# A change to a kernel

A Trainium2 kernel in Tile for eight cores. Each change is traced through the code before it is run; then its result is given, and at the end why.

## The inputs

From the reference program:

~~~python
kernel_name = 'mk_seq_postln_d1_jaxref_r8_811099'
~~~

The reference program's inputs, by name, type and shape, before any split over the cores:

~~~text
L0_attn_x: bfloat16 [8, 512, 128]
L0_attn_proj_mat: bfloat16 [8, 128]
L0_attn_Wq: bfloat16 [128, 128]
L0_attn_bq: bfloat16 [128]
L0_attn_Wk: bfloat16 [128, 128]
L0_attn_bk: bfloat16 [128]
L0_attn_Wv: bfloat16 [128, 128]
L0_attn_bv: bfloat16 [128]
L0_attn_Wo: bfloat16 [128, 128]
L0_attn_bo: bfloat16 [128]
L0_ffn_W1: bfloat16 [8, 128, 512]
L0_ffn_b1: bfloat16 [8, 512]
L0_ffn_W2: bfloat16 [8, 512, 128]
L0_ffn_b2: bfloat16 [8, 128]
L0_ffn_Wr: bfloat16 [128, 8]
L0_ffn_br: bfloat16 [8]
~~~

## The kernel

This version passes the check below.

~~~python
import contextlib
import math
import concourse.bass as bass
import concourse.tile as tile
from concourse import mybir
F32 = mybir.dt.float32
F16 = mybir.dt.float16
BF16 = mybir.dt.bfloat16
I16 = mybir.dt.int16
ALU = mybir.AluOpType
ACTF = mybir.ActivationFunctionType
ENG = mybir.EngineType
MAGIC = 12582912.0
TURN = 65536.0
P_SCALE = 4096.0
Q_SCALE = TURN / (2.0 * math.pi * math.sqrt(8.0)) / P_SCALE
EPS = 1e-5
def input_shard_spec():
    return {"L0_attn_x": (("core_a", "core_b", "hbm"), None, None)}
def kernel(tc, ins, outs):
    nc = tc.nc
    out = outs[0]
    I = {k.split("_", 1)[1]: v for k, v in ins.items()}
    groups = [list(range(8))]
    es = contextlib.ExitStack()
    with es:
        cp = es.enter_context(tc.sbuf_pool(name="const", bufs=1))
        fp = es.enter_context(tc.sbuf_pool(name="feat", bufs=3))
        wp = es.enter_context(tc.sbuf_pool(name="work", bufs=2))
        hp = es.enter_context(tc.sbuf_pool(name="hid", bufs=8))
        pf = es.enter_context(tc.psum_pool(name="pf", bufs=2))
        kpools = contextlib.ExitStack()
        pk = kpools.enter_context(tc.psum_pool(name="pk", bufs=2))
        psm = kpools.enter_context(tc.psum_pool(name="pks", bufs=1))
        x_sb = cp.tile([128, 4, 128], BF16, name="x_sb")
        nc.sync.dma_start(out=x_sb[:], in_=I["attn_x"][0].rearrange("(p t) d -> p t d", t=4))
        w_sb = cp.tile([128, 4, 128], BF16, name="w_sb")
        nc.scalar.dma_start(out=w_sb[:, 0, :], in_=I["attn_Wk"][:, :])
        prep = cp.tile([64, 128], BF16, name="prep")
        nc.sync.dma_start(out=prep[:], in_=I["attn_proj_mat"][:, :].unsqueeze(0).broadcast_to([8, 8, 128]))
        nc.scalar.preload_act_table_set("silu_and_others")
        ident = cp.tile([128, 128], BF16, name="ident")
        nc.gpsimd.memset(ident[:], 1.0)
        nc.gpsimd.affine_select(out=ident[:], in_=ident[:], pattern=[[-1, 128]], compare_op=ALU.is_equal, fill=0.0, base=0, channel_multiplier=1)
        rows = cp.tile([1, 4, 128], BF16, name="rows")
        nc.gpsimd.dma_start(out=rows[:, 0, :], in_=I["attn_bk"][:].unsqueeze(0))
        mask = cp.tile([64, 8], F32, name="mask")
        nc.gpsimd.memset(mask[:], P_SCALE)
        nc.gpsimd.affine_select(out=mask[:], in_=mask[:], pattern=[[-8, 8]], compare_op=ALU.is_ge, fill=0.0, base=0, channel_multiplier=1)
        nc.gpsimd.affine_select(out=mask[:], in_=mask[:], pattern=[[8, 8]], compare_op=ALU.is_ge, fill=0.0, base=7, channel_multiplier=-1)
        for i, n in ((2, "attn_bv"), (1, "attn_bq"), (3, "attn_bo")):
            nc.gpsimd.dma_start(out=rows[:, i, :], in_=I[n][:].unsqueeze(0))
        for i, n in ((1, "attn_Wv"), (2, "attn_Wq"), (3, "attn_Wo")):
            nc.sync.dma_start(out=w_sb[:, i, :], in_=I[n][:, :])
        w1 = cp.tile([128, 8, 512], BF16, name="w1")
        w1r = cp.tile([127, 8, 512], BF16, name="w1r")
        w2 = cp.tile([128, 8, 4, 128], BF16, name="w2")
        b2 = cp.tile([8, 128], BF16, name="b2")
        wr = cp.tile([128, 8], BF16, name="wr")
        wr16 = cp.tile([128, 8], F16, name="wr16")
        wrr = cp.tile([128, 8], BF16, name="wrr")
        nc.gpsimd.memset(wrr[:], 0.0)
        nc.sync.dma_start(out=wr[0:127], in_=I["ffn_Wr"][0:127, :])
        nc.sync.dma_start(out=wr[127:128], in_=I["ffn_br"][:].unsqueeze(0))
        nc.sync.dma_start(out=wrr[0:127], in_=I["ffn_Wr"][127:128, :].broadcast_to([127, 8]))
        nc.sync.dma_start(out=w1[0:127], in_=I["ffn_W1"][:, 0:127, :].rearrange("e d h -> d e h"))
        nc.sync.dma_start(out=w1r[:], in_=I["ffn_W1"][:, 127, :].unsqueeze(0).broadcast_to([127, 8, 512]))
        nc.sync.dma_start(out=w1[127:128], in_=I["ffn_b1"][:, :].unsqueeze(0))
        nc.sync.dma_start(out=w2[:], in_=I["ffn_W2"][:, :, :].rearrange("e (p c) d -> p e c d", c=4))
        nc.sync.dma_start(out=b2[:], in_=I["ffn_b2"][:, :])
        kT = cp.tile([65, 2, 512], F16, name="kT")
        qT = cp.tile([65, 2, 512], F16, name="qT")
        bdp = cp.tile([65, 8, 128], BF16, name="bdp")
        ones = cp.tile([1, 512], BF16, name="ones")
        nc.vector.memset(bdp[64:65], MAGIC)
        nc.vector.memset(ones[:], 1.0)
        nc.vector.memset(kT[64:65], 1.0)
        nc.gpsimd.memset(qT[64:65], 1.0)
        mhalf = cp.tile([128, 128], F16, name="mhalf")
        nc.gpsimd.memset(mhalf[:], -0.5)
        pw = cp.tile([128, 1], F32, name="pw")
        nc.gpsimd.memset(pw[:], -0.5)
        x1T = cp.tile([128, 4, 128], F16, name="x1T")
        nc.gpsimd.memset(x1T[:], 1.0)
        kvpad = cp.tile([128, 2, 4, 4, 32], F16, name="kvpad")
        nc.gpsimd.memset(kvpad[:].rearrange("p a b c d -> p (a b c d)"), 0.0)
        ident16 = cp.tile([128, 128], F16, name="ident16")
        nc.gpsimd.tensor_copy(out=ident16[:], in_=ident[:])
        xT = cp.tile([128, 4, 128], BF16, name="xT")
        wT = cp.tile([128, 4, 128], BF16, name="wT")
        xTf = xT[:].rearrange("p t q -> p (t q)")
        v_sb = cp.tile([128, 4, 128], F16, name="v_sb")
        m8 = cp.tile([128, 4, 8], F32, name="m8")
        sin_s = 2.0 * math.pi / TURN
        half_s = math.pi / TURN
        def sines(ps, n, s_out, u_out, sq):
            w = ps[:].bitcast(I16).rearrange("p (n two) -> p n two", two=2)[:, :, 0]
            hs = wp.tile([128, 1024], F16, name="hs", tag="hs", bufs=4)
            nc.scalar.activation(hs[:, 0:n], w, ACTF.Sin, scale=half_s)
            nc.scalar.activation(s_out, w, ACTF.Sin, scale=sin_s)
            sq.tensor_tensor(out=u_out, in0=hs[:, 0:n], in1=hs[:, 0:n], op=ALU.mult)
        def new_feat():
            return fp.tile([128, 2048], F16, name="fs", tag="fs"), fp.tile([128, 2048], F16, name="fu", tag="fu")
        def project(tgt, wi, ri, lo, hi, first, pool, tag):
            n = hi - lo
            for a in range(2):
                ps = pool.tile([64, 512], F32, name="pj", tag=tag)
                nc.tensor.matmul(ps[:, 0:n], wT[:, wi, 64 * a : 64 * a + 64], xTf[:, lo:hi], start=True, stop=False)
                nc.tensor.matmul(ps[:, 0:n], rows[:, ri, 64 * a : 64 * a + 64], ones[:, 0:n], start=False, stop=True)
                if first and a == 0:
                    nc.scalar.activation(tgt[0:64, a, lo:hi], ps[:, 0:n], ACTF.Copy, scale=Q_SCALE)
                else:
                    nc.vector.tensor_scalar(out=tgt[0:64, a, lo:hi], in0=ps[:, 0:n], scalar1=Q_SCALE, scalar2=None, op0=ALU.mult)
        with tc.manual_schedule(engines={ENG.PE, ENG.Activation}):
            pt = psm.tile([128, 4, 128], BF16, name="pt", tag="misc")
            for t in range(4):
                nc.tensor.transpose(pt[:, t, :], x_sb[:, t, :], ident[:])
            pt2 = psm.tile([128, 4, 128], BF16, name="pt2", tag="kv")
            nc.tensor.transpose(pt2[:, 0, :], w_sb[:, 0, :], ident[:])
            nc.vector.tensor_copy(out=xT[:, 0:1, :], in_=pt[:, 0:1, :])
            nc.scalar.copy(out=wT[:, 0, :], in_=pt2[:, 0, :])
            for j in range(8):
                if j % 3 != 2:
                    nc.vector.tensor_scalar(out=bdp[0:64, j, :], in0=prep[:], scalar1=mask[:, j : j + 1], scalar2=None, op0=ALU.mult)
                else:
                    nc.scalar.activation(bdp[0:64, j, :], prep[:], ACTF.Copy, scale=mask[:, j : j + 1])
            project(kT, 0, 0, 0, 128, True, pk, "kf")
            nc.vector.tensor_copy(out=xT[:, 1:4, :], in_=pt[:, 1:4, :])
            KF = [new_feat() for _ in range(3)]
            KF.append(None)
            def kmm(ps, t, a, hh):
                nc.tensor.matmul(ps, kT[:, a, 128 * t : 128 * t + 128], bdp[:, 4 * hh : 4 * hh + 4, :], start=True, stop=True)
            def kunit(u):
                ps = pk.tile([128, 1024], F32, name="ps", tag="kf")
                for hh in range(2):
                    kmm(ps[:, 512 * hh : 512 * hh + 512], u // 2, u % 2, hh)
                return ps
            def ksines(u, ps):
                if u // 2 == 3 and u % 2 == 0:
                    KF[3] = new_feat()
                sl = slice(1024 * (u % 2), 1024 * (u % 2) + 1024)
                sines(ps, 1024, KF[u // 2][0][:, sl], KF[u // 2][1][:, sl], nc.vector)
            u0 = []
            for hh in range(2):
                ps = pf.tile([128, 512], F32, name="psf", tag="f")
                kmm(ps[:], 0, 0, hh)
                u0.append(ps)
            KP = {1: kunit(1)}
            for hh in range(2):
                sl = slice(512 * hh, 512 * hh + 512)
                sines(u0[hh], 512, KF[0][0][:, sl], KF[0][1][:, sl], nc.vector)
            for i in (1, 2, 3):
                nc.tensor.transpose(pt2[:, i, :], w_sb[:, i, :], ident[:])
            nc.vector.tensor_copy(out=wT[:, 1:4, :], in_=pt2[:, 1:4, :])
            project(kT, 0, 0, 128, 512, False, pf, "f")
            KP[2] = kunit(2)
            ksines(1, KP[1])
            pv = psm.tile([128, 4, 128], F32, name="pv", tag="misc")
            for t in range(4):
                nc.tensor.matmul(pv[:, t, :], xT[:, t, :], wT[:, 1, :], start=True, stop=False, skip_group_check=True)
                nc.tensor.matmul(pv[:, t, :], ones[:, 0:128], rows[:, 2, :], start=False, stop=True, skip_group_check=True)
            nc.vector.tensor_copy(out=v_sb[:], in_=pv[:])
            kv = psm.tile([128, 2, 128], F32, name="kv", tag="kv")
            warm = psm.tile([128, 512], F32, name="warm", tag="misc")
            def kvmm(u):
                t, a = u // 2, u % 2
                if a == 0:
                    nc.tensor.matmul(kv[:, 0, :], mhalf[:], v_sb[:, t, :], start=(t == 0), stop=False, skip_group_check=True)
                for h in range(8 * a, 8 * a + 8):
                    for c, f in ((0, KF[t][1]), (1, KF[t][0])):
                        nc.tensor.matmul(kv[:, c, 8 * h : 8 * h + 8], f[:, 128 * h : 128 * h + 128], v_sb[:, t, 8 * h : 8 * h + 8],
                                         start=False, stop=(u == 7 or u == 6), skip_group_check=True)
            def qmm(t, q):
                ps = pf.tile([128, 512], F32, name="psf", tag="f")
                for j in range(4):
                    nc.tensor.matmul(ps[:, 128 * j : 128 * j + 128], bdp[:, 4 * (q % 2) + j, :], qT[:, q // 2, 128 * t : 128 * t + 128], start=True, stop=True)
                return ps
            F = [None] * 4
            P = {}
            for u in range(8):
                if u >= 1 and u + 2 < 8:
                    KP[u + 2] = kunit(u + 2)
                if u >= 1 and u + 1 < 8:
                    ksines(u + 1, KP[u + 1])
                if u == 2:
                    project(qT, 2, 1, 0, 512, False, pf, "f")
                if u == 6:
                    for q in range(2):
                        P[0, q] = qmm(0, q)
                if u >= 3:
                    for k in range(3):
                        nc.tensor.matmul(warm[:], mhalf[:], KF[u // 2][0][:, 1024 * (u % 2) : 1024 * (u % 2) + 512], start=True, stop=True)
                kvmm(u)
        nc.vector.tensor_tensor(out=wr16[:], in0=wr[:], in1=wrr[:], op=ALU.subtract)
        for e in range(0, 8, 2):
            nc.vector.tensor_tensor(out=w1[0:127, e : e + 2], in0=w1[0:127, e : e + 2], in1=w1r[:, e : e + 2], op=ALU.subtract)
        kvc = cp.tile([128, 128], F16, name="kvc")
        for c, sc in ((0, 4.0 / 128), (1, 1.0 / 128)):
            dst = bass.AP(tensor=kvpad[:].tensor, offset=kvpad[:, c, 0, 0, 0:8].offset, ap=[kvpad[:].ap[0], [128, 4], [40, 4], [1, 8]])
            nc.vector.tensor_scalar(out=dst, in0=kv[:, c, :].rearrange("p (g j d) -> p g j d", g=4, j=4), scalar1=sc, scalar2=None, op0=ALU.mult)
        nc.vector.tensor_scalar(out=kvc[:], in0=kv[:, 0, :], scalar1=4.0 / 128, scalar2=None, op0=ALU.mult)
        kpools.close()
        pz_pool = es.enter_context(tc.psum_pool(name="pz", bufs=2))
        pe_pool = es.enter_context(tc.psum_pool(name="pe", bufs=2))
        psa = es.enter_context(tc.psum_pool(name="psa", bufs=1))
        def qsines(t, q):
            sl = slice(512 * q, 512 * q + 512)
            sines(P[t, q], 512, F[t][0][:, sl], F[t][1][:, sl], nc.vector if t < 2 else nc.gpsimd)
        def ln_stats(src):
            st = wp.tile([128, 6], F32, name="st")
            mv = wp.tile([128, 2], F32, name="mv")
            rs = wp.tile([128, 1], F32, name="rs")
            nc.vector.bn_stats(out=st[:], in_=src)
            nc.vector.bn_aggr(out=mv[:], in_=st[:])
            nc.gpsimd.tensor_scalar(out=rs[:], in0=mv[:, 1:2], scalar1=EPS, scalar2=None, op0=ALU.add)
            nc.gpsimd.tensor_tensor(out=rs[:], in0=rs[:], in1=pw[:], op=ALU.pow)
            return mv, rs
        def ln_apply(dst, src, mv, rs):
            nc.vector.tensor_scalar(out=dst, in0=src, scalar1=mv[:, 0:1], scalar2=rs[:], op0=ALU.subtract, op1=ALU.mult)
        X1, R, RT = {}, {}, {}
        def attend(t):
            fs, fu = F[t]
            po = psa.tile([128, 128], F32, name="po", tag="att")
            for j in range(4):
                for c, f in ((0, fu), (1, fs)):
                    for g in range(4):
                        h = 4 * g + j
                        nc.tensor.matmul(po[32 * g : 32 * g + 32, :], kvpad[:, c, g, j, :], f[:, 128 * h : 128 * h + 128],
                                         start=(j == 0 and c == 0), stop=False, skip_group_check=True)
            for g in range(4):
                nc.tensor.matmul(po[32 * g : 32 * g + 32, :], kvc[:, 32 * g : 32 * g + 32], mhalf[:], start=False, stop=True, skip_group_check=True)
            yield
            oT = wp.tile([128, 128], F16, name="oT")
            nc.vector.tensor_copy(out=oT[:], in_=po[:])
            py = psa.tile([128, 128], F32, name="py", tag="att")
            nc.tensor.matmul(py[:], xT[:, t, :], ident[:], start=True, stop=False)
            nc.tensor.matmul(py[:], ones[:, 0:128], rows[:, 3, :], start=False, stop=False)
            nc.tensor.matmul(py[:], oT[:], wT[:, 3, :], start=False, stop=True)
            yield
            mv, rs = ln_stats(py[:])
            yield
            yield
            x1 = wp.tile([128, 128], F16, name="x1", bufs=3)
            X1[t] = x1
            ln_apply(x1[:], py[:], mv, rs)
            pT = psa.tile([128, 128], F16, name="pT", tag="att")
            nc.tensor.transpose(pT[:], x1[:], ident16[:])
            yield
            nc.vector.tensor_copy(out=x1T[0:127, t, :], in_=pT[0:127, :])
            pl = psa.tile([128, 8], F32, name="pl", tag="att")
            nc.tensor.matmul(pl[:], x1T[:, t, :], wr16[:], start=True, stop=True)
            yield
            lg = wp.tile([128, 8], F32, name="lg")
            nc.vector.tensor_copy(out=lg[:], in_=pl[:])
            nc.vector.max(out=m8[:, t, :], in_=lg[:])
            nb = wp.tile([128, 1], F32, name="nb")
            nc.vector.tensor_scalar(out=nb[:], in0=m8[:, t, 0:1], scalar1=m8[:, t, 1:2], scalar2=-0.5, op0=ALU.add, op1=ALU.mult)
            th = wp.tile([128, 8], F32, name="th")
            nc.scalar.activation(th[:], lg[:], ACTF.Tanh, bias=nb[:])
            mk = wp.tile([128, 8], F32, name="mk")
            nc.vector.tensor_scalar(out=mk[:], in0=lg[:], scalar1=m8[:, t, 1:2], scalar2=0.5, op0=ALU.is_ge, op1=ALU.mult)
            yield
            r = wp.tile([128, 8], F16, name="r")
            R[t] = r
            nc.vector.scalar_tensor_tensor(out=r[:], in0=th[:], scalar=1.0, in1=mk[:], op0=ALU.add, op1=ALU.mult)
            prT = psa.tile([8, 128], F16, name="prT", tag="att")
            nc.tensor.transpose(prT[:], r[:], ident16[:])
            yield
            rT = wp.tile([8, 128], F16, name="rT")
            RT[t] = rT
            nc.vector.tensor_copy(out=rT[:], in_=prT[:])
            yield
        PZ, HT, PE_, SC = {}, {}, {}, {}
        def w1mm(t, e):
            pz = pz_pool.tile([128, 512], F32, name="pz", tag="pz")
            for c in range(4):
                lw = w1[:, e, :].rearrange("p (h c) -> p c h", c=4)[:, c, :]
                nc.tensor.matmul(pz[:, 128 * c : 128 * c + 128], lw, x1T[:, t, :], start=True, stop=True)
            PZ[t, e] = pz
        def relu(t, e):
            ht = hp.tile([128, 4, 128], BF16, name="ht", tag="ht")
            if e % 2 == 0 and not (t > 1 and e == 4):
                nc.vector.tensor_scalar(out=ht[:].rearrange("p a b -> p (a b)"), in0=PZ[t, e][:], scalar1=0.0, scalar2=None, op0=ALU.max)
            else:
                nc.scalar.activation(ht[:].rearrange("p a b -> p (a b)"), PZ[t, e][:], ACTF.Relu)
            HT[t, e] = ht
        def w2mm(t, e):
            if e % 4 == 0:
                PE_[t, e // 4] = pe_pool.tile([128, 4, 128], F32, name="pe", tag="pe")
            for c in range(4):
                nc.tensor.matmul(PE_[t, e // 4][:, e % 4, :], HT[t, e][:, c, :], w2[:, e, c, :], start=(c == 0), stop=(c == 3), skip_group_check=True)
        def weigh(t, half):
            sc = wp.tile([128, 4, 128], BF16, name="sc", tag="sc", bufs=3)
            nc.vector.tensor_tensor(out=sc[:], in0=PE_[t, half][:], in1=R[t][:, 4 * half : 4 * half + 4].unsqueeze(2).broadcast_to([128, 4, 128]), op=ALU.mult)
            SC[t, half] = sc
        def finish(t):
            weigh(t, 1)
            py = psa.tile([128, 128], F32, name="py2", tag="fin")
            nc.tensor.matmul(py[:], ident16[:], X1[t][:], start=True, stop=False)
            nc.tensor.matmul(py[:], RT[t][:], b2[:], start=False, stop=False)
            for e4 in range(4):
                nc.tensor.matmul(py[:], ident[:], SC[t, 0][:, e4, :], start=False, stop=False)
            yield
            for e4 in range(4):
                nc.tensor.matmul(py[:], ident[:], SC[t, 1][:, e4, :], start=False, stop=(e4 == 3))
            yield
            mv, rs = ln_stats(py[:])
            yield
            yield
            y = wp.tile([128, 128], BF16, name="y")
            ln_apply(y[:], py[:], mv, rs)
            every = cp.tile([128, 8, 128], BF16, name=f"every{t}")
            with tc.collective(replica_groups=groups, shared_outs=[every[:]], sems=1) as cc:
                (recv,) = cc.sems
                inc = cc.remote_dma_broadcast_einops(every[:], y[:], remote_sem=recv, repeat="R p f -> S p R f")
                cc.wait_inc(recv, inc, acquire=[every[:]])
            nc.sync.dma_start(out=out[:, :, :].rearrange("r (p t) d -> p t r d", t=4)[:, t], in_=every[:])
            yield
        def go(gen):
            if gen is not None:
                next(gen, None)
        def keep_warm(t, q):
            pw_ = psa.tile([128, 512], F32, name="warmq", tag="fin")
            for k in range(2):
                nc.tensor.matmul(pw_[:], mhalf[:], F[t][0][:, 512 * q : 512 * q + 512], start=True, stop=True)
        with tc.manual_schedule(engines={ENG.PE, ENG.Activation, ENG.DVE}):
            F[0] = new_feat()
            F[1] = new_feat()
            att = {0: attend(0)}
            for q in range(4):
                qsines(0, q)
                P[(0, q + 2) if q < 2 else (1, q - 2)] = qmm(0, q + 2) if q < 2 else qmm(1, q - 2)
                keep_warm(0, q)
            go(att[0])
            for q in range(4):
                go(att[0])
                qsines(1, q)
                if q < 2:
                    P[1, q + 2] = qmm(1, q + 2)
                elif q == 2:
                    F[2] = new_feat()
                    P[2, 0] = qmm(2, 0)
                if q < 2:
                    keep_warm(1, q)
            go(att[0])
            w1mm(0, 0)
            go(att[0])
            P[2, 1] = qmm(2, 1)
            qsines(2, 0)
            fin = None
            for t in range(4):
                if t < 3:
                    att[t + 1] = attend(t + 1)
                nxt = att.get(t + 1)
                f_next = t + 2 if t < 2 else None
                for i in range(8):
                    if i < 7:
                        w1mm(t, i + 1)
                    elif t < 3:
                        w1mm(t + 1, 0)
                    relu(t, i)
                    if i == 0 or (t == 0 and i == 1):
                        go(att[t])
                    if f_next and i in (0, 2, 4):
                        qsines(f_next, i // 2 + 1)
                    if f_next and i in (0, 2):
                        P[f_next, i // 2 + 2] = qmm(f_next, i // 2 + 2)
                    if t == 0 and i == 4:
                        F[3] = new_feat()
                        P[3, 0] = qmm(3, 0)
                    if t == 0 and i == 6:
                        qsines(3, 0)
                        P[3, 1] = qmm(3, 1)
                    if i > 0:
                        w2mm(t, i - 1)
                    elif t > 0:
                        w2mm(t - 1, 7)
                    if i in (1, 2, 3, 4, 5):
                        go(fin)
                    go(nxt)
                    if i == 5:
                        weigh(t, 0)
                fin = finish(t)
            w2mm(3, 7)
            for _ in range(5):
                go(fin)
~~~

## The check

Each version is built for the chip and then run in the instruction-level simulator with its race detector on. The run must end, and the outputs must be finite and agree with the reference within bounds. A version can fail by a data race, a semaphore race, a deadlock, NaN or inf, wrong values, a read of memory that it has not written, or a refusal by the build. The simulator fills memory that was never written with NaN and refuses most reads of bytes that still belong to an earlier tile. Tile gives a tile its slot at its first write; tiles of one tag take their slots in the order in which the code first writes them, while other ready work may be reordered; a deadlock over slots is found when the kernel is built.

## Change 1, to the kernel above

~~~diff
--- before.py
+++ after.py
@@ -15,6 +15,23 @@
 P_SCALE = 4096.0
 Q_SCALE = TURN / (2.0 * math.pi * math.sqrt(8.0)) / P_SCALE
 EPS = 1e-5
+ORDER = """
+sh00:A sh01:A sq00:D ss00:A sq01:G ss01:A ps02:P wm00:P sh02:A ps03:P wm01:P sh03:A sq02:D ss02:A sq03:D ss03:A ps12:P wm02:P
+sh12:A ps10:P po0:P sh10:A sq12:D wm03:P ss12:A sq10:D ss10:A oT0:D ps11:P py0:P wm12:P sh11:A bn0:D ps13:P ag0:D wm10:P ss11:A
+sq11:D ad0:G pw0:G sh13:A wm11:P ps23:P ss13:A lg0:D sq13:G m80:D x10:D sh23:A mk0:D ps21:P nb0:D pT0:P wm13:P th0:A sq23:D x1T0:A
+po1:P sh21:A r0:D ss23:A rB00:P sq21:D rB01:P ss21:A oT1:D ps22:P xr00:D py1:P prT0:P sh22:A ps32:P xr01:D w100:P rT0:A w102:P
+ss22:A sq22:G re00:D res0:P w105:P re02:A ps20:P bn1:D w200:P re05:A ag1:D w107:P ad1:G w101:P sh20:A pw1:G re07:D w205:P re01:A
+w104:P sq20:G w202:P lg1:D re04:D ss20:A w103:P w106:P sh32:A w207:P m81:D x11:D w201:P re03:A nb1:D po2:P sq32:G mk1:D re06:D
+th1:A ss32:A w203:P r1:D oT2:D w206:P w204:P py2:P pT1:P b20:D rB10:P bn2:D x1T1:A rB11:P a20:D ag2:D ps30:P xr10:D d20:G ad2:G
+ps31:P p20:G sh30:A prT1:P xr11:D w111:P pw2:G rT1:A w113:P ss30:A re11:D w116:P sq30:G re13:A ps33:P y0:D w112:P re16:A lg2:D
+w114:P m82:D x12:D res1:P sh33:A w213:P re14:D w216:P re12:A w115:P sq33:G mk2:D pT2:P nb2:D w214:P sh31:A re15:D w117:P x1T2:A
+w110:P th2:A re17:D w212:P sq31:G ss31:A w215:P w211:P re10:A r2:D rB20:P ss33:A rB21:P xr20:D w210:P w217:P po3:P xr21:D b21:D
+w123:P oT3:D w126:P a21:D re23:A w124:P d21:G re26:D py3:P p21:G prT2:P re24:A w125:P bn3:D rT2:A w120:P y1:D re25:A w121:P ag3:D
+re20:D res2:P ad3:G w224:P re21:A pw3:G w122:P w225:P re22:D w127:P w221:P re27:A w226:P lg3:D m83:D w223:P x13:D w220:P nb3:D
+mk3:D pT3:P w222:P th3:A x1T3:D w227:P r3:D rB31:P b22:D prT3:P rB30:P a22:D xr31:D rT3:A d22:G p22:G xr30:D w136:P w134:P re36:A
+y2:D w130:P re34:D res3:P re30:A w131:P w236:P re31:D w132:P w137:P re32:A w234:P re37:D w135:P w231:P re35:A w133:P w237:P re33:D
+w230:P w232:P w235:P w233:P b23:D a23:D d23:G p23:G y3:D
+"""
 def input_shard_spec():
     return {"L0_attn_x": (("core_a", "core_b", "hbm"), None, None)}
 def kernel(tc, ins, outs):
@@ -57,40 +74,43 @@
         w2 = cp.tile([128, 8, 4, 128], BF16, name="w2")
         b2 = cp.tile([8, 128], BF16, name="b2")
         wr = cp.tile([128, 8], BF16, name="wr")
-        wr16 = cp.tile([128, 8], F16, name="wr16")
-        wrr = cp.tile([128, 8], BF16, name="wrr")
-        nc.gpsimd.memset(wrr[:], 0.0)
-        nc.sync.dma_start(out=wr[0:127], in_=I["ffn_Wr"][0:127, :])
-        nc.sync.dma_start(out=wr[127:128], in_=I["ffn_br"][:].unsqueeze(0))
-        nc.sync.dma_start(out=wrr[0:127], in_=I["ffn_Wr"][127:128, :].broadcast_to([127, 8]))
+        nc.sync.dma_start(out=wr[:], in_=I["ffn_Wr"][:, :])
+        brb = cp.tile([128, 8], BF16, name="brb")
+        nc.sync.dma_start(out=brb[:], in_=I["ffn_br"][:].unsqueeze(0).broadcast_to([128, 8]))
+        bocol = cp.tile([128, 1], BF16, name="bocol")
+        nc.gpsimd.dma_start(out=bocol[:], in_=I["attn_bo"][:].unsqueeze(1), allow_slow_non_contiguous=True)
         nc.sync.dma_start(out=w1[0:127], in_=I["ffn_W1"][:, 0:127, :].rearrange("e d h -> d e h"))
         nc.sync.dma_start(out=w1r[:], in_=I["ffn_W1"][:, 127, :].unsqueeze(0).broadcast_to([127, 8, 512]))
         nc.sync.dma_start(out=w1[127:128], in_=I["ffn_b1"][:, :].unsqueeze(0))
         nc.sync.dma_start(out=w2[:], in_=I["ffn_W2"][:, :, :].rearrange("e (p c) d -> p e c d", c=4))
         nc.sync.dma_start(out=b2[:], in_=I["ffn_b2"][:, :])
-        kT = cp.tile([65, 2, 512], F16, name="kT")
-        qT = cp.tile([65, 2, 512], F16, name="qT")
-        bdp = cp.tile([65, 8, 128], BF16, name="bdp")
+        kT = cp.tile([128, 2, 512], F16, name="kT")
+        qT = cp.tile([128, 2, 512], F16, name="qT")
+        bdp = cp.tile([128, 8, 128], BF16, name="bdp")
         ones = cp.tile([1, 512], BF16, name="ones")
-        nc.vector.memset(bdp[64:65], MAGIC)
+        nc.vector.memset(bdp[64:128], MAGIC / 64)
         nc.vector.memset(ones[:], 1.0)
-        nc.vector.memset(kT[64:65], 1.0)
-        nc.gpsimd.memset(qT[64:65], 1.0)
+        nc.vector.memset(kT[64:128], 1.0)
+        nc.gpsimd.memset(qT[64:128], 1.0)
         mhalf = cp.tile([128, 128], F16, name="mhalf")
         nc.gpsimd.memset(mhalf[:], -0.5)
         pw = cp.tile([128, 1], F32, name="pw")
         nc.gpsimd.memset(pw[:], -0.5)
-        x1T = cp.tile([128, 4, 128], F16, name="x1T")
-        nc.gpsimd.memset(x1T[:], 1.0)
+        x1t = cp.tile([128, 4, 128], F16, name="x1t")
+        nc.gpsimd.memset(x1t[:], 1.0)
         kvpad = cp.tile([128, 2, 4, 4, 32], F16, name="kvpad")
         nc.gpsimd.memset(kvpad[:].rearrange("p a b c d -> p (a b c d)"), 0.0)
-        ident16 = cp.tile([128, 128], F16, name="ident16")
-        nc.gpsimd.tensor_copy(out=ident16[:], in_=ident[:])
+        cen = cp.tile([128, 128], BF16, name="cen")
+        nc.gpsimd.tensor_scalar(out=cen[:], in0=ident[:], scalar1=-1.0 / 128, scalar2=None, op0=ALU.add)
+        xin = cp.tile([128, 136], F16, name="xin")
+        nc.gpsimd.tensor_copy(out=xin[:, 0:128], in_=ident[:])
+        ident16 = xin[:, 0:128]
+        woT = cp.tile([128, 136], F16, name="woT")
+        bo16 = cp.tile([1, 136], F16, name="bo16")
         xT = cp.tile([128, 4, 128], BF16, name="xT")
         wT = cp.tile([128, 4, 128], BF16, name="wT")
         xTf = xT[:].rearrange("p t q -> p (t q)")
         v_sb = cp.tile([128, 4, 128], F16, name="v_sb")
-        m8 = cp.tile([128, 4, 8], F32, name="m8")
         sin_s = 2.0 * math.pi / TURN
         half_s = math.pi / TURN
         def sines(ps, n, s_out, u_out, sq):
@@ -151,7 +171,8 @@
                 sines(u0[hh], 512, KF[0][0][:, sl], KF[0][1][:, sl], nc.vector)
             for i in (1, 2, 3):
                 nc.tensor.transpose(pt2[:, i, :], w_sb[:, i, :], ident[:])
-            nc.vector.tensor_copy(out=wT[:, 1:4, :], in_=pt2[:, 1:4, :])
+            nc.vector.tensor_copy(out=wT[:, 1:3, :], in_=pt2[:, 1:3, :])
+            nc.vector.tensor_copy(out=woT[:, 0:128], in_=pt2[:, 3, :])
             project(kT, 0, 0, 128, 512, False, pf, "f")
             KP[2] = kunit(2)
             ksines(1, KP[1])
@@ -160,8 +181,12 @@
                 nc.tensor.matmul(pv[:, t, :], xT[:, t, :], wT[:, 1, :], start=True, stop=False, skip_group_check=True)
                 nc.tensor.matmul(pv[:, t, :], ones[:, 0:128], rows[:, 2, :], start=False, stop=True, skip_group_check=True)
             nc.vector.tensor_copy(out=v_sb[:], in_=pv[:])
+            pw3 = psm.tile([128, 24], F32, name="pw3", tag="misc")
+            nc.tensor.matmul(pw3[:, 0:8], cen[:], wr[:], start=True, stop=True)
+            nc.vector.tensor_copy(out=xin[:, 128:136], in_=pw3[:, 0:8])
+            pw4 = psm.tile([128, 24], F32, name="pw4", tag="misc")
+            nc.vector.tensor_copy(out=bo16[:, 0:128], in_=rows[:, 3, :])
             kv = psm.tile([128, 2, 128], F32, name="kv", tag="kv")
-            warm = psm.tile([128, 512], F32, name="warm", tag="misc")
             def kvmm(u):
                 t, a = u // 2, u % 2
                 if a == 0:
@@ -170,12 +195,16 @@
                     for c, f in ((0, KF[t][1]), (1, KF[t][0])):
                         nc.tensor.matmul(kv[:, c, 8 * h : 8 * h + 8], f[:, 128 * h : 128 * h + 128], v_sb[:, t, 8 * h : 8 * h + 8],
                                          start=False, stop=(u == 7 or u == 6), skip_group_check=True)
+            def router_fold():
+                nc.tensor.matmul(pw4[:, 0:8], w_sb[:, 3, :], xin[:, 128:136], start=True, stop=True)
+                nc.tensor.matmul(pw4[0:1, 8:16], bocol[:], xin[:, 128:136], start=True, stop=True)
+                nc.vector.tensor_copy(out=woT[:, 128:136], in_=pw4[:, 0:8])
+                nc.vector.tensor_copy(out=bo16[:, 128:136], in_=pw4[0:1, 8:16])
             def qmm(t, q):
                 ps = pf.tile([128, 512], F32, name="psf", tag="f")
                 for j in range(4):
                     nc.tensor.matmul(ps[:, 128 * j : 128 * j + 128], bdp[:, 4 * (q % 2) + j, :], qT[:, q // 2, 128 * t : 128 * t + 128], start=True, stop=True)
                 return ps
-            F = [None] * 4
             P = {}
             for u in range(8):
                 if u >= 1 and u + 2 < 8:
@@ -187,11 +216,12 @@
                 if u == 6:
                     for q in range(2):
                         P[0, q] = qmm(0, q)
+                if u == 2:
+                    router_fold()
+                    warm = psm.tile([128, 512], F32, name="warm", tag="misc")
                 if u >= 3:
-                    for k in range(3):
-                        nc.tensor.matmul(warm[:], mhalf[:], KF[u // 2][0][:, 1024 * (u % 2) : 1024 * (u % 2) + 512], start=True, stop=True)
+                    nc.tensor.matmul(warm[:], mhalf[:], KF[u // 2][0][:, 1024 * (u % 2) : 1024 * (u % 2) + 512], start=True, stop=True)
                 kvmm(u)
-        nc.vector.tensor_tensor(out=wr16[:], in0=wr[:], in1=wrr[:], op=ALU.subtract)
         for e in range(0, 8, 2):
             nc.vector.tensor_tensor(out=w1[0:127, e : e + 2], in0=w1[0:127, e : e + 2], in1=w1r[:, e : e + 2], op=ALU.subtract)
         kvc = cp.tile([128, 128], F16, name="kvc")
@@ -200,187 +230,183 @@
             nc.vector.tensor_scalar(out=dst, in0=kv[:, c, :].rearrange("p (g j d) -> p g j d", g=4, j=4), scalar1=sc, scalar2=None, op0=ALU.mult)
         nc.vector.tensor_scalar(out=kvc[:], in0=kv[:, 0, :], scalar1=4.0 / 128, scalar2=None, op0=ALU.mult)
         kpools.close()
-        pz_pool = es.enter_context(tc.psum_pool(name="pz", bufs=2))
-        pe_pool = es.enter_context(tc.psum_pool(name="pe", bufs=2))
-        psa = es.enter_context(tc.psum_pool(name="psa", bufs=1))
-        def qsines(t, q):
-            sl = slice(512 * q, 512 * q + 512)
-            sines(P[t, q], 512, F[t][0][:, sl], F[t][1][:, sl], nc.vector if t < 2 else nc.gpsimd)
-        def ln_stats(src):
-            st = wp.tile([128, 6], F32, name="st")
-            mv = wp.tile([128, 2], F32, name="mv")
-            rs = wp.tile([128, 1], F32, name="rs")
-            nc.vector.bn_stats(out=st[:], in_=src)
-            nc.vector.bn_aggr(out=mv[:], in_=st[:])
-            nc.gpsimd.tensor_scalar(out=rs[:], in0=mv[:, 1:2], scalar1=EPS, scalar2=None, op0=ALU.add)
-            nc.gpsimd.tensor_tensor(out=rs[:], in0=rs[:], in1=pw[:], op=ALU.pow)
-            return mv, rs
-        def ln_apply(dst, src, mv, rs):
-            nc.vector.tensor_scalar(out=dst, in0=src, scalar1=mv[:, 0:1], scalar2=rs[:], op0=ALU.subtract, op1=ALU.mult)
-        X1, R, RT = {}, {}, {}
-        def attend(t):
-            fs, fu = F[t]
-            po = psa.tile([128, 128], F32, name="po", tag="att")
+        pz_pool = es.enter_context(tc.psum_pool(name="pz", bufs=3))
+        patt = es.enter_context(tc.psum_pool(name="patt", bufs=2))
+        pacc = es.enter_context(tc.psum_pool(name="pacc", bufs=1))
+        T = {}
+        OPS = {}
+        def op(f):
+            OPS[f.__name__] = f
+            return f
+        def fkey(t):
+            if ("fs", t) not in T:
+                T["fs", t], T["fu", t] = new_feat()
+            return T["fs", t], T["fu", t]
+        def phase(t, q):
+            w = T["ps", t, q][:].bitcast(I16).rearrange("p (n two) -> p n two", two=2)[:, :, 0]
+            return w, slice(512 * q, 512 * q + 512)
+        @op
+        def ps(e, t, q):
+            T["ps", t, q] = qmm(t, q)
+        @op
+        def sh(e, t, q):
+            T["hs", t, q] = wp.tile([128, 512], F16, name="hs5", tag="hs5", bufs=5)
+            nc.scalar.activation(T["hs", t, q][:], phase(t, q)[0], ACTF.Sin, scale=half_s)
+        @op
+        def ss(e, t, q):
+            w, sl = phase(t, q)
+            nc.scalar.activation(fkey(t)[0][:, sl], w, ACTF.Sin, scale=sin_s)
+        @op
+        def sq(e, t, q):
+            e.tensor_tensor(out=fkey(t)[1][:, 512 * q : 512 * q + 512], in0=T["hs", t, q][:], in1=T["hs", t, q][:], op=ALU.mult)
+        @op
+        def wm(e, t, q):
+            pw_ = pz_pool.tile([128, 512], F32, name="warmq", tag="pz")
+            nc.tensor.matmul(pw_[:], mhalf[:], fkey(t)[0][:, 512 * q : 512 * q + 512], start=True, stop=True)
+        def copy(e, out, in_):
+            if e is nc.scalar:
+                e.copy(out=out, in_=in_)
+            else:
+                e.tensor_copy(out=out, in_=in_)
+        @op
+        def po(e, t):
+            fs, fu = fkey(t)
+            p = T["po", t] = patt.tile([128, 128], F32, name="po", tag="att")
             for j in range(4):
                 for c, f in ((0, fu), (1, fs)):
                     for g in range(4):
                         h = 4 * g + j
-                        nc.tensor.matmul(po[32 * g : 32 * g + 32, :], kvpad[:, c, g, j, :], f[:, 128 * h : 128 * h + 128],
+                        nc.tensor.matmul(p[32 * g : 32 * g + 32, :], kvpad[:, c, g, j, :], f[:, 128 * h : 128 * h + 128],
                                          start=(j == 0 and c == 0), stop=False, skip_group_check=True)
             for g in range(4):
-                nc.tensor.matmul(po[32 * g : 32 * g + 32, :], kvc[:, 32 * g : 32 * g + 32], mhalf[:], start=False, stop=True, skip_group_check=True)
-            yield
-            oT = wp.tile([128, 128], F16, name="oT")
-            nc.vector.tensor_copy(out=oT[:], in_=po[:])
-            py = psa.tile([128, 128], F32, name="py", tag="att")
-            nc.tensor.matmul(py[:], xT[:, t, :], ident[:], start=True, stop=False)
-            nc.tensor.matmul(py[:], ones[:, 0:128], rows[:, 3, :], start=False, stop=False)
-            nc.tensor.matmul(py[:], oT[:], wT[:, 3, :], start=False, stop=True)
-            yield
-            mv, rs = ln_stats(py[:])
-            yield
-            yield
-            x1 = wp.tile([128, 128], F16, name="x1", bufs=3)
-            X1[t] = x1
-            ln_apply(x1[:], py[:], mv, rs)
-            pT = psa.tile([128, 128], F16, name="pT", tag="att")
-            nc.tensor.transpose(pT[:], x1[:], ident16[:])
-            yield
-            nc.vector.tensor_copy(out=x1T[0:127, t, :], in_=pT[0:127, :])
-            pl = psa.tile([128, 8], F32, name="pl", tag="att")
-            nc.tensor.matmul(pl[:], x1T[:, t, :], wr16[:], start=True, stop=True)
-            yield
-            lg = wp.tile([128, 8], F32, name="lg")
-            nc.vector.tensor_copy(out=lg[:], in_=pl[:])
-            nc.vector.max(out=m8[:, t, :], in_=lg[:])
-            nb = wp.tile([128, 1], F32, name="nb")
-            nc.vector.tensor_scalar(out=nb[:], in0=m8[:, t, 0:1], scalar1=m8[:, t, 1:2], scalar2=-0.5, op0=ALU.add, op1=ALU.mult)
-            th = wp.tile([128, 8], F32, name="th")
-            nc.scalar.activation(th[:], lg[:], ACTF.Tanh, bias=nb[:])
-            mk = wp.tile([128, 8], F32, name="mk")
-            nc.vector.tensor_scalar(out=mk[:], in0=lg[:], scalar1=m8[:, t, 1:2], scalar2=0.5, op0=ALU.is_ge, op1=ALU.mult)
-            yield
-            r = wp.tile([128, 8], F16, name="r")
-            R[t] = r
-            nc.vector.scalar_tensor_tensor(out=r[:], in0=th[:], scalar=1.0, in1=mk[:], op0=ALU.add, op1=ALU.mult)
-            prT = psa.tile([8, 128], F16, name="prT", tag="att")
-            nc.tensor.transpose(prT[:], r[:], ident16[:])
-            yield
-            rT = wp.tile([8, 128], F16, name="rT")
-            RT[t] = rT
-            nc.vector.tensor_copy(out=rT[:], in_=prT[:])
-            yield
-        PZ, HT, PE_, SC = {}, {}, {}, {}
-        def w1mm(t, e):
-            pz = pz_pool.tile([128, 512], F32, name="pz", tag="pz")
+                nc.tensor.matmul(p[32 * g : 32 * g + 32, :], kvc[:, 32 * g : 32 * g + 32], mhalf[:], start=False, stop=True, skip_group_check=True)
+        @op
+        def oT(e, t):
+            T["oT", t] = wp.tile([128, 128], F16, name="oT")
+            copy(e, T["oT", t][:], T["po", t][:])
+        @op
+        def py(e, t):
+            p = T["py", t] = patt.tile([128, 136], F32, name="py", tag="att")
+            nc.tensor.matmul(p[:], xT[:, t, :], xin[:], start=True, stop=False)
+            nc.tensor.matmul(p[:], ones[:, 0:128], bo16[:], start=False, stop=False)
+            nc.tensor.matmul(p[:], T["oT", t][:], woT[:], start=False, stop=True)
+        def bn_(t, k, src):
+            T["st", t, k] = wp.tile([128, 6], F32, name="st")
+            nc.vector.bn_stats(out=T["st", t, k][:], in_=src)
+        def ag_(t, k):
+            T["mv", t, k] = wp.tile([128, 2], F32, name="mv", bufs=4)
+            nc.vector.bn_aggr(out=T["mv", t, k][:], in_=T["st", t, k][:])
+        def ad_(t, k):
+            T["rs", t, k] = wp.tile([128, 1], F32, name="rs", bufs=4)
+            nc.gpsimd.tensor_scalar(out=T["rs", t, k][:], in0=T["mv", t, k][:, 1:2], scalar1=EPS, scalar2=None, op0=ALU.add)
+        def pw_(t, k):
+            nc.gpsimd.tensor_tensor(out=T["rs", t, k][:], in0=T["rs", t, k][:], in1=pw[:], op=ALU.pow)
+        def norm(t, k, dst, src):
+            nc.vector.tensor_scalar(out=dst, in0=src, scalar1=T["mv", t, k][:, 0:1], scalar2=T["rs", t, k][:], op0=ALU.subtract, op1=ALU.mult)
+        OPS["bn"] = lambda e, t: bn_(t, 0, T["py", t][:, 0:128])
+        OPS["ag"] = lambda e, t: ag_(t, 0)
+        OPS["ad"] = lambda e, t: ad_(t, 0)
+        OPS["pw"] = lambda e, t: pw_(t, 0)
+        OPS["b2"] = lambda e, t: bn_(t, 1, T["acc", t][:])
+        OPS["a2"] = lambda e, t: ag_(t, 1)
+        OPS["d2"] = lambda e, t: ad_(t, 1)
+        OPS["p2"] = lambda e, t: pw_(t, 1)
+        @op
+        def lg(e, t):
+            T["lg", t] = wp.tile([128, 8], F32, name="lg")
+            nc.vector.scalar_tensor_tensor(out=T["lg", t][:], in0=T["py", t][:, 128:136], scalar=T["rs", t, 0][:], in1=brb[:], op0=ALU.mult, op1=ALU.add)
+        @op
+        def x1(e, t):
+            T["x1", t] = wp.tile([128, 128], F16, name="x1", bufs=3)
+            norm(t, 0, T["x1", t][:], T["py", t][:, 0:128])
+        @op
+        def pT(e, t):
+            T["pT", t] = patt.tile([128, 128], F16, name="pT", tag="att")
+            nc.tensor.transpose(T["pT", t][:], T["x1", t][:], ident16)
+        @op
+        def x1T(e, t):
+            copy(e, x1t[0:127, t, :], T["pT", t][0:127, :])
+        @op
+        def m8(e, t):
+            T["m8", t] = wp.tile([128, 8], F32, name="m8")
+            nc.vector.max(out=T["m8", t][:], in_=T["lg", t][:])
+        @op
+        def nb(e, t):
+            T["nb", t] = wp.tile([128, 1], F32, name="nb")
+            m = T["m8", t]
+            nc.vector.tensor_scalar(out=T["nb", t][:], in0=m[:, 0:1], scalar1=m[:, 1:2], scalar2=-0.5, op0=ALU.add, op1=ALU.mult)
+        @op
+        def mk(e, t):
+            T["mk", t] = wp.tile([128, 8], F32, name="mk")
+            nc.vector.tensor_scalar(out=T["mk", t][:], in0=T["lg", t][:], scalar1=T["m8", t][:, 1:2], scalar2=0.5, op0=ALU.is_ge, op1=ALU.mult)
+        @op
+        def th(e, t):
+            T["th", t] = wp.tile([128, 8], F32, name="th")
+            nc.scalar.activation(T["th", t][:], T["lg", t][:], ACTF.Tanh, bias=T["nb", t][:])
+        @op
+        def r(e, t):
+            T["r", t] = wp.tile([128, 8], F16, name="r")
+            nc.vector.scalar_tensor_tensor(out=T["r", t][:], in0=T["th", t][:], scalar=1.0, in1=T["mk", t][:], op0=ALU.add, op1=ALU.mult)
+        @op
+        def rB(e, t, h):
+            p = T["rB", t, h] = pz_pool.tile([128, 4, 128], F32, name="rB", tag="pz")
+            for k in range(4):
+                i = 4 * h + k
+                nc.tensor.matmul(p[:, k, :], T["r", t][:, i : i + 1].broadcast_to([128, 128]), ident16, start=True, stop=True)
+        @op
+        def xr(e, t, h):
+            if h == 0 or ("xr", t) not in T:
+                T["xr", t] = wp.tile([128, 8, 128], F16, name="xr")
+            nc.vector.tensor_tensor(out=T["xr", t][:, 4 * h : 4 * h + 4, :], in0=T["rB", t, h][:],
+                                    in1=x1t[:, t, :].unsqueeze(1).broadcast_to([128, 4, 128]), op=ALU.mult)
+        @op
+        def prT(e, t):
+            T["prT", t] = patt.tile([8, 128], F16, name="prT", tag="att")
+            nc.tensor.transpose(T["prT", t][:], T["r", t][:], ident16)
+        @op
+        def rT(e, t):
+            T["rT", t] = wp.tile([8, 128], F16, name="rT")
+            copy(e, T["rT", t][:], T["prT", t][:])
+        @op
+        def res(e, t):
+            T["acc", t] = pacc.tile([128, 128], F32, name="acc", tag="acc")
+            T["left", t] = 8
+            nc.tensor.matmul(T["acc", t][:], ident16, T["x1", t][:], start=True, stop=False, skip_group_check=True)
+            nc.tensor.matmul(T["acc", t][:], T["rT", t][:], b2[:], start=False, stop=False, skip_group_check=True)
+        @op
+        def w1_(e, t, i):
+            p = T["pz", t, i] = pz_pool.tile([128, 512], F32, name="pz", tag="pz")
             for c in range(4):
-                lw = w1[:, e, :].rearrange("p (h c) -> p c h", c=4)[:, c, :]
-                nc.tensor.matmul(pz[:, 128 * c : 128 * c + 128], lw, x1T[:, t, :], start=True, stop=True)
-            PZ[t, e] = pz
-        def relu(t, e):
-            ht = hp.tile([128, 4, 128], BF16, name="ht", tag="ht")
-            if e % 2 == 0 and not (t > 1 and e == 4):
-                nc.vector.tensor_scalar(out=ht[:].rearrange("p a b -> p (a b)"), in0=PZ[t, e][:], scalar1=0.0, scalar2=None, op0=ALU.max)
+                lw = w1[:, i, :].rearrange("p (h c) -> p c h", c=4)[:, c, :]
+                nc.tensor.matmul(p[:, 128 * c : 128 * c + 128], lw, T["xr", t][:, i, :], start=True, stop=True)
+        @op
+        def re(e, t, i):
+            ht = T["ht", t, i] = hp.tile([128, 512], BF16, name="ht", tag="ht")
+            if e is nc.scalar:
+                e.activation(ht[:], T["pz", t, i][:], ACTF.Relu)
             else:
-                nc.scalar.activation(ht[:].rearrange("p a b -> p (a b)"), PZ[t, e][:], ACTF.Relu)
-            HT[t, e] = ht
-        def w2mm(t, e):
-            if e % 4 == 0:
-                PE_[t, e // 4] = pe_pool.tile([128, 4, 128], F32, name="pe", tag="pe")
+                e.tensor_scalar(out=ht[:], in0=T["pz", t, i][:], scalar1=0.0, scalar2=None, op0=ALU.max)
+        @op
+        def w2_(e, t, i):
+            T["left", t] -= 1
             for c in range(4):
-                nc.tensor.matmul(PE_[t, e // 4][:, e % 4, :], HT[t, e][:, c, :], w2[:, e, c, :], start=(c == 0), stop=(c == 3), skip_group_check=True)
-        def weigh(t, half):
-            sc = wp.tile([128, 4, 128], BF16, name="sc", tag="sc", bufs=3)
-            nc.vector.tensor_tensor(out=sc[:], in0=PE_[t, half][:], in1=R[t][:, 4 * half : 4 * half + 4].unsqueeze(2).broadcast_to([128, 4, 128]), op=ALU.mult)
-            SC[t, half] = sc
-        def finish(t):
-            weigh(t, 1)
-            py = psa.tile([128, 128], F32, name="py2", tag="fin")
-            nc.tensor.matmul(py[:], ident16[:], X1[t][:], start=True, stop=False)
-            nc.tensor.matmul(py[:], RT[t][:], b2[:], start=False, stop=False)
-            for e4 in range(4):
-                nc.tensor.matmul(py[:], ident[:], SC[t, 0][:, e4, :], start=False, stop=False)
-            yield
-            for e4 in range(4):
-                nc.tensor.matmul(py[:], ident[:], SC[t, 1][:, e4, :], start=False, stop=(e4 == 3))
-            yield
-            mv, rs = ln_stats(py[:])
-            yield
-            yield
-            y = wp.tile([128, 128], BF16, name="y")
-            ln_apply(y[:], py[:], mv, rs)
+                nc.tensor.matmul(T["acc", t][:], T["ht", t, i][:, 128 * c : 128 * c + 128], w2[:, i, c, :], start=False,
+                                 stop=(c == 3 and T["left", t] == 0), skip_group_check=True)
+        OPS["w1"], OPS["w2"] = OPS["w1_"], OPS["w2_"]
+        @op
+        def y(e, t):
+            yt = wp.tile([128, 128], BF16, name="y")
+            norm(t, 1, yt[:], T["acc", t][:])
             every = cp.tile([128, 8, 128], BF16, name=f"every{t}")
             with tc.collective(replica_groups=groups, shared_outs=[every[:]], sems=1) as cc:
                 (recv,) = cc.sems
-                inc = cc.remote_dma_broadcast_einops(every[:], y[:], remote_sem=recv, repeat="R p f -> S p R f")
+                inc = cc.remote_dma_broadcast_einops(every[:], yt[:], remote_sem=recv, repeat="R p f -> S p R f")
                 cc.wait_inc(recv, inc, acquire=[every[:]])
             nc.sync.dma_start(out=out[:, :, :].rearrange("r (p t) d -> p t r d", t=4)[:, t], in_=every[:])
-            yield
-        def go(gen):
-            if gen is not None:
-                next(gen, None)
-        def keep_warm(t, q):
-            pw_ = psa.tile([128, 512], F32, name="warmq", tag="fin")
-            for k in range(2):
-                nc.tensor.matmul(pw_[:], mhalf[:], F[t][0][:, 512 * q : 512 * q + 512], start=True, stop=True)
+        T["ps", 0, 0], T["ps", 0, 1] = P[0, 0], P[0, 1]
+        engine = {"P": nc.tensor, "A": nc.scalar, "D": nc.vector, "G": nc.gpsimd}
         with tc.manual_schedule(engines={ENG.PE, ENG.Activation, ENG.DVE}):
-            F[0] = new_feat()
-            F[1] = new_feat()
-            att = {0: attend(0)}
-            for q in range(4):
-                qsines(0, q)
-                P[(0, q + 2) if q < 2 else (1, q - 2)] = qmm(0, q + 2) if q < 2 else qmm(1, q - 2)
-                keep_warm(0, q)
-            go(att[0])
-            for q in range(4):
-                go(att[0])
-                qsines(1, q)
-                if q < 2:
-                    P[1, q + 2] = qmm(1, q + 2)
-                elif q == 2:
-                    F[2] = new_feat()
-                    P[2, 0] = qmm(2, 0)
-                if q < 2:
-                    keep_warm(1, q)
-            go(att[0])
-            w1mm(0, 0)
-            go(att[0])
-            P[2, 1] = qmm(2, 1)
-            qsines(2, 0)
-            fin = None
-            for t in range(4):
-                if t < 3:
-                    att[t + 1] = attend(t + 1)
-                nxt = att.get(t + 1)
-                f_next = t + 2 if t < 2 else None
-                for i in range(8):
-                    if i < 7:
-                        w1mm(t, i + 1)
-                    elif t < 3:
-                        w1mm(t + 1, 0)
-                    relu(t, i)
-                    if i == 0 or (t == 0 and i == 1):
-                        go(att[t])
-                    if f_next and i in (0, 2, 4):
-                        qsines(f_next, i // 2 + 1)
-                    if f_next and i in (0, 2):
-                        P[f_next, i // 2 + 2] = qmm(f_next, i // 2 + 2)
-                    if t == 0 and i == 4:
-                        F[3] = new_feat()
-                        P[3, 0] = qmm(3, 0)
-                    if t == 0 and i == 6:
-                        qsines(3, 0)
-                        P[3, 1] = qmm(3, 1)
-                    if i > 0:
-                        w2mm(t, i - 1)
-                    elif t > 0:
-                        w2mm(t - 1, 7)
-                    if i in (1, 2, 3, 4, 5):
-                        go(fin)
-                    go(nxt)
-                    if i == 5:
-                        weigh(t, 0)
-                fin = finish(t)
-            w2mm(3, 7)
-            for _ in range(5):
-                go(fin)
+            for word in ORDER.split():
+                name, e = word.split(":")
+                base = next(k for k in sorted(OPS, key=len, reverse=True) if name.startswith(k) and name[len(k) :].isdigit())
+                OPS[base](engine[e], *[int(c) for c in name[len(base) :]])
~~~

### Trace

1. Hunks in order.
 - ORDER: a schedule string of `name:engine` words.
 - Const tiles: `wr` loaded whole; new `brb`, `bocol`, `cen`, `xin` [128,136], `woT`, `bo16`. `kT`, `qT` and `bdp` grow to 128 partitions, with constant rows 64..127. `x1T` becomes `x1t`.
 - First phase: `wT[:,3]` moves to `woT`; `pw3` and `pw4` join tag "misc" (1 slot); `router_fold` at u==2; `warm` is created there, one matmul instead of three.
 - Second phase: pools pz 3, patt 2, pacc 1. The generators become ops keyed in `T`, run by parsing ORDER.

2. Does the MAGIC split keep its value? 12582912/64 = 196608 = 1.5·2^17, exact in bf16, and 64 rows of `kT` or `qT` at 1.0 give 64·196608 = MAGIC. Rows 64..127 are written by `memset(bdp[64:128])`, `memset(kT[64:128])` and `memset(qT[64:128])`; rows 0..63 are written by the projections and the mask products. Partial sums near 2^23 may round slightly differently, a unit of phase in 65536. No failure here.

3. Is the router folding right? `cen` = ident − 1/128, and 127/128 is exact in bf16. `pw3` = cen·Wr, copied to `xin[:,128:136]`; columns 0..127 come from the gpsimd copy of `ident`. `pw4[:,0:8]` = Wo.T·(cen Wr) with lhsT `w_sb[:,3,:]`; `pw4[0:1,8:16]` = bo·(cen Wr). The second start=True clears bits of the quadrant and not data, as the Trainium skill's PSUM page says, and the first group is already closed. So py columns 128..135 hold the centred residual times Wr, and `lg` multiplies by rs and adds `brb`. That is the layer-normed logit. `woT` and `bo16` have all 136 columns written.

4. Slots of "misc": pt, pv, pw3, pw4, warm, in the order PE first writes them. pw3 is freed by its copy to `xin`, pw4 by the two copies in `router_fold`, and warm is first written at u=3. Closed. Banks: first phase pk 4 + psm 2 + pf 2 = 8; second phase pf 2 + pz 3 + patt 2 + pacc 1 = 8.

5. Does the parser pick the right op? `res0` takes "res", `re00` takes "re", `r0` takes "r", `x1T0` takes "x1T", and `w100` takes "w1" with (0,0), since "w1_" does not prefix it. `b20` takes "b2" with t=0. The G words are only sq, ad, pw, d and p ops, whose operands are all SBUF, so GpSimd never touches PSUM.

6. Can PE stall for ever on patt? PE order of tag "att": po0, py0, pT0, po1, py1, prT0, po2, py2, pT1, prT1, pT2, po3, py3, prT2, pT3, prT3. The tight place is prT1, with py2 and pT1 live. `x1T1:A` frees pT1 and depends on nothing later on PE, so a free slot appears. py2 need not be freed first; its readers `lg2` and `x12` sit behind re11, which needs w111 after prT1. Allocation is from a free pool, so the pT1 slot serves.

7. pacc: res1 waits for `y0`. The D words before y0 end in xr10, xr11, re11; re11 needs w111, which PE issues before res1. The eight w2 words of t=0 (00,05,02,07,01,03,06,04) all precede res1, and res0 precedes them, so "left" starts at 8 and stop falls on the last. pz with 3 slots: rB00, rB01, w100, then w102 takes rB00's slot after xr00, and w105 takes rB01's after xr01. Progress holds.

8. The algebra of the FFN: r ≥ 0, so relu(r·z) = r·relu(z). `rB` multiplies a column of r broadcast over 128 stationary columns by the identity, giving r[n,i] on every partition. `x1t` row 127 stays 1.0, so b1 is scaled by r too. acc = x1 + rT·b2 + the sum of w2. Correct.

9. The tile `xr` is created by op `xr`:
 `if h == 0 or ("xr", t) not in T:` then `T["xr", t] = wp.tile([128, 8, 128], F16, name="xr")`.
 Question: does the order of halves matter?
 - t=0: `xr00` then `xr01`. h=0 creates the tile and writes 0:4; h=1 finds the key and writes 4:8. Whole.
 - t=1: `xr10`, `xr11`; t=2: `xr20`, `xr21`. Whole.
 - t=3: the words read `rB31:P b22:D prT3:D rB30:P`-style, with `xr31:D` first, then `rT3:A d22:G p22:G xr30:D`. The exact engine letter of prT3 is P; the order of the two xr words is what counts.
 At `xr31` the key is absent, so tile A is made and A[:,4:8] written. At `xr30` h == 0 is true whatever T holds, so a second tile B is made, B[:,0:4] written, and T["xr",3] becomes B. A is never read.

10. Who reads B? The words after `xr30` are `w136:P w134:P`, then w130, w131, w132, w137, w135, w133. Each takes `T["xr", t][:, i, :]` when called, hence B. The first, w136, reads B[:,6,:], and nothing wrote B[:,4:8] under that tile. No w13x word stands before xr30, so none reads A. The halves 4..7 are lost for t=3.

11. What lies in those bytes? wp has bufs=2 and tag "xr" is the variable-free default, 2048 bytes per partition. The first writes run xr0, xr1, xr2, A, B, so B takes a slot used before by xr0, xr1 or xr2. Bytes of B[:,4:8] still belong to that earlier tile, and the simulator refuses such a read. Fresh memory would be NaN instead, but with three prior tiles in two slots this does not arise. The slots are free in time: the w12x matmuls all precede, and A has no reader. So no deadlock comes before it.

12. Other places: SBUF growth is small (xr 4 KiB, hs5 5 KiB per partition) and far from the limit. The hs5 ring of 5 is freed by sq ops placed ahead. fs/fu have 3 slots; F3's first write `ss32` needs only F0 released by po0, well earlier. The VectorE ops `lg`, `xr` and norm take one PSUM tensor each. `bocol` loads one element per partition.

13. Weighing: the split `xr` tile for t=3 is certain on every schedule, since it is fixed while the code is traced. No earlier refusal, race or deadlock shows in the printed lines. The forecast is a run that stops at the w136 matmul on bytes of `xr` tile B that were never written and still carry an earlier tile's data.

Verdict before the run: it reads memory that it has not written, or goes out of bounds (chance of passing: 4 in 100).

### Result

The version read memory that it had not written, or went out of bounds.

~~~text
concourse.bass_interp.WorkerFailure: Worker process crashed during simulation: 3 (exit code 1), 6 (exit code 1), 8 (exit code 1)
Worker 3 raised RuntimeError: Attempt to read data for sbuf tensor xr_1289 (id: 165) accessed memory that's potentially conflicting with
- xr_1078 (line 359, id: 134)
(The other workers' errors are in this exception's `raised`, and on stderr.)
~~~

## Trying a fix

Steps 9 to 11 found this. Worker 3's `xr_1289` fits their tile B, and `xr_1078` (line 359) the slot's earlier owner, likely a previous `xr`. The fault is `h == 0 or`; `ORDER` is sound, so a repair must create one tile per t.

~~~diff
--- before.py
+++ after.py
@@ -356,5 +356,5 @@
         @op
         def xr(e, t, h):
-            if h == 0 or ("xr", t) not in T:
+            if ("xr", t) not in T:
                 T["xr", t] = wp.tile([128, 8, 128], F16, name="xr")
             nc.vector.tensor_tensor(out=T["xr", t][:, 4 * h : 4 * h + 4, :], in0=T["rB", t, h][:],
~~~

For t=3, `xr31` now creates the tile and `xr30` fills its other half, so all eight `w13x` words read written bytes. The other t keep their order. Four `xr` tiles use two slots, and the fourth needs only the second's readers finished, which PE issues long before. Each t has eight `w1`, `re` and `w2` words. The remaining risk is a hidden fault in the last output tile or in the new router arithmetic, which no finished run has compared. Chance of passing: 90 in 100.

The patched version passed the check.

The pass confirms that one `xr` tile per `t` clears the refusal, and it settles the forecast's doubts about the last output tile and the router arithmetic for the simulator only; the patched version was not run on a chip. The patch cures the fault: expert halves of `t` 3 now share a tile. It gives up no part of the change and adds no wait by hand. The code shows no second guard of this kind to mend.

## Why change 1 failed

The deciding rule comes from the check: it refuses most reads of bytes that still belong to an earlier tile. Before the change there was no `xr` tile: each `w1mm` read `x1T` itself, so no order of halves could split a tile.

On a chip (not run), experts 4 to 7 of `t` 3 would multiply another tile's activations, giving wrong values.

The trace in hindsight. Step 9 decided it, with steps 10 and 11 giving the reader and the old bytes. Step 12 says F3's write "needs only F0 released by po0": false, since `wm03:P` also reads F0's `fs` and stands after `po0:P` in ORDER; it still comes well before `ss32`, so nothing changes. The same step calls `ss32` F3's first write: `sq32:G` stands before it in ORDER and writes F3's `fu`, whose slot `po0` does free, so this changes nothing either. Step 9 quotes "prT3:D": ORDER has `prT3:P`, as that step itself adds. The patched version leaves every other line alone, so its pass settles the doubts on slots, PSUM tags and router folding for the simulator only.

To carry over. Where a tile is created lazily by one of several ops that fill it, and a hand-written order decides which runs first, check every index in that order for a creation guard that fires twice and replaces the tile already part-written.
